# A change to a kernel

A Trainium2 kernel in raw Bass. Each change is traced through the code before it is run; then its result is given, and at the end why.

## The inputs

From the reference program:

~~~python
kernel_name = 'mk_sandwich_d1_jaxref_r4_36eee2'
~~~

The reference program's inputs, by name, type and shape:

~~~text
L0_attn_x: float32 [4, 1024, 512]
L0_attn_w_qkv: float32 [1536, 512]
L0_attn_b_qkv: float32 [1536]
L0_attn_w_out: float32 [512, 512]
L0_attn_b_out: float32 [512]
L0_ffn_gate_w: float32 [512, 1536]
L0_ffn_up_w: float32 [512, 1536]
L0_ffn_down_w: float32 [1536, 512]
L0_ffn_gate_scale: float32 [1536]
L0_ffn_up_scale: float32 [1536]
L0_ffn_down_scale: float32 [512]
~~~

## The kernel

This version passes the check below. Parts that the changes do not touch are left out, as marked.

~~~python
from contextlib import ExitStack
import numpy as np
import concourse.bass as bass
from concourse import mybir
F32 = mybir.dt.float32
F16 = mybir.dt.float16
U32 = mybir.dt.uint32
ALU = mybir.AluOpType
ACT = mybir.ActivationFunctionType
AX = mybir.AxisListType
P = 128
D = 512
KT = D // P
I = 1536
IT = I // P
H = 16
DH = D // H
HG = P // DH
TOK = 256
T = TOK // P
# ... lines 21 to 28 left out
def sandwich(nc, x, w_qkv_t, b_qk, b_v, w_out_t, b_out, gate_w, up_w, down_w, gate_s, up_s, down_s,
             mask_c, decay_q_c, decay_k_c, lam_c, eye_c, out):
    units = x.shape[0] // TOK
    per_seq = 1024 // TOK
    chunks = T * per_seq
    x_u = x.rearrange("(n t p) d -> n p t d", t=T, p=P)
    out_u = out.rearrange("(n t p) d -> n t p d", t=T, p=P)
    with ExitStack() as ctx:
        def sb(name, shape, dt=F32):
            return ctx.enter_context(nc.sbuf_tensor(name, shape, dt))
        def sem(name):
            return ctx.enter_context(nc.semaphore(name))
        dram_qk = nc.dram_tensor("dram_qk", [units, 2, 2, P, KT * TOK], F16, kind="Internal").ap()
        dram_kd = nc.dram_tensor("dram_kd", [units, 2, P, KT * TOK], F16, kind="Internal").ap()
        dram_v = nc.dram_tensor("dram_v", [units, T, P, 2 * D], F16, kind="Internal").ap()
        w_pool = sb("w_pool", [P, KT * 3 * D])
        w_halves = w_pool[:, :].bitcast(F16).rearrange("p (s k n) -> p s k n", s=2, k=KT)
        wqkv_hi, wqkv_lo = w_halves[:, 0], w_halves[:, 1]
        h_hl = w_pool[:, 0:3072].bitcast(F16).rearrange("p (s k t) -> p s k t", s=2, k=IT)
        sil = w_pool[:, 3072:3584].rearrange("p (j t) -> p j t", j=2)
        y2 = w_pool[:, 3584:4608].rearrange("p (t d) -> p t d", t=T)
        h32 = w_pool[:, 4608:5632].rearrange("p (i n) -> p i n", i=2)
        wout_hl = sb("wout_hl", [P, 2, KT, D], F16)
        gate_q = sb("gate_q", [P, KT, I], F16)
        up_q = sb("up_q", [P, KT, I], F16)
        down_q = sb("down_q", [P, IT, D], F16)
# ... lines 55 to 59 left out
        bv = sb("bv", [P, D])
        bo = sb("bo", [P, D])
        ds_t = sb("ds_t", [P, D])
        gs_t = sb("gs_t", [P, IT])
        us_t = sb("us_t", [P, IT])
# ... lines 65 to 67 left out
        eps_t = sb("eps_t", [P, 2, T])
        qk_hl = sb("qk_hl", [P, 2, 2 * KT, TOK], F16)
        q32 = sb("q32", [P, 2, 2, TOK])
        kd32 = sb("kd32", [P, KT, TOK])
        kd_hl = sb("kd_hl", [P, 2, KT, TOK], F16)
        v32 = sb("v32", [P, T, D])
        vv = sb("vv", [P, T, 2 * D], F16)
        att_pool = sb("att_pool", [P, KT * 3 * D])
        f_pool = sb("f_pool", [P, 8192])
        pr_hl = att_pool[:, 4096:KT * 3 * D].bitcast(F16).rearrange("p (s h c) -> p s h c", s=2, h=H)
# ... lines 78 to 80 left out
        kt_0 = sb("kt_0", [P, T, 2, D], F16)
        vva_0 = sb("vva_0", [P, T, 2 * D], F16)
# ... lines 83 to 87 left out
        qn_pool = sb("qn_pool", [P, 2 * KT * TOK])
# ... lines 89 to 96 left out
        x_first = f_magic[0][:, 0:KT * TOK].rearrange("p (k t) -> p k t", k=KT)
        p32 = sb("p32", [P, 2, D])
        o32 = sb("o32", [P, T, D])
        o_t = sb("o_t", [P, 2, KT, TOK], F16)
        o_scale = sb("o_scale", [P, 2, 5, T])
        xr = sb("xr", [P, 3, T, D])
        y32 = sb("y32", [P, T, D])
        hl_1 = sb("hl_1", [P, T, 2, D], F16)
        stats = sb("stats", [P, 4, T, 6])
        mv = sb("mv", [P, 4, T, 2])
        rstd = sb("rstd", [P, 4, 3, T])
        bank = [ctx.enter_context(nc.psum_tensor(f"bank{n}", [P, D], F32)) for n in range(6)]
        att = ctx.enter_context(nc.psum_tensor("att", [P, 2 * D], F32))
        b_gate, b_up = bank[0], bank[1]
        b_t = [bank[2][:, :], bank[3][:, :]]
        b_s = [bank[4], bank[5]]
        b_y = [att[:, 0:D], att[:, D:2 * D]]
# ... lines 114 to 138 left out
        v_spilled = [sem(f"v_spilled{t}") for t in range(T)]
        stored = [sem(f"stored{t}") for t in range(T)]
        qk_mm, v_mm, score_mm, carry_mm, state_mm, att_mm = (
            sem("qk_mm"), sem("v_mm"), sem("score_mm"), sem("carry_mm"), sem("state_mm"), sem("att_mm"))
        out_mm, gate_mm, up_mm, down_mm = sem("out_mm"), sem("gate_mm"), sem("up_mm"), sem("down_mm")
        x_hi_d, x_lo_d = sem("x_hi_d"), sem("x_lo_d")
        q_d, q_hi_d, q_lo_d = sem("q_d"), sem("q_hi_d"), sem("q_lo_d")
        k_hi_d, k_lo_d, kd_d, kd_hi_d, kd_lo_d = (
            sem("k_hi_d"), sem("k_lo_d"), sem("kd_d"), sem("kd_hi_d"), sem("kd_lo_d"))
        v_d, v_hi_d, v_lo_d = sem("v_d"), sem("v_hi_d"), sem("v_lo_d")
        p_d, p_hi_d, p_lo_d = sem("p_d"), sem("p_hi_d"), sem("p_lo_d")
        state_0, carry_d, state_dec, state_u, state_hi_d, state_lo_d = (
            sem("state_0"), sem("carry_d"), sem("state_dec"), sem("state_u"), sem("state_hi_d"), sem("state_lo_d"))
        o_half_d, o_d, o_max_d, o_exp_d, o_div_d, o_mul_d, o_hi_d, o_lo_d = (
# ... lines 153 to 158 stand in the diff
        mv_d = [sem(f"mv_d{n}") for n in range(4)]
        ve_d = [sem(f"ve_d{n}") for n in range(4)]
        pow_d = [sem(f"pow_d{n}") for n in range(4)]
        rs_d = [sem(f"rs_d{n}") for n in range(4)]
        nrm_d = [sem(f"nrm_d{n}") for n in range(4)]
        N_TAB, N_SCL = 3, 3
        LN_X, LN_Y, LN_X1, LN_Y2 = range(4)
        def at_least(engine, done, count):
            if count > 0:
                engine.wait_ge(done, count)
        def piece_in(n):
            w, k = (gate_w, up_w, down_w)[n // 4], n % 4
            if n < 8:
                return w[k * P:(k + 1) * P, :]
            return w[3 * k * P:3 * (k + 1) * P, :].rearrange("(c p) n -> p c n", p=P)
        def stage_for(n):
            return f_stage[n % 3] if n < 8 else f_stage[n % 3].rearrange("p (c n) -> p c n", n=D)
        def piece_out(n):
            if n < 8:
                return (gate_q, up_q)[n // 4][:, n % 4]
            return down_q[:, 3 * (n % 4):3 * (n % 4) + 3].rearrange("p c n -> p (c n)")
        UNIT_STEPS = {6: ((0, 0),), 7: ((0, 1),), 8: ((0, 2),), 9: ((0, 3),),
                      11: ((1, 0),), 12: ((1, 1), (1, 2)), 13: ((1, 3),)}
        def x_src(n):
            return xr[:, n % 2]
# ... lines 184 to 187 left out
        x_odd = xr[:, 2].rearrange("p t d -> p (t d)").bitcast(F16).rearrange("p (s k t) -> p s k t", s=2, k=KT)
# ... lines 189 to 193 left out
            return x_turned[n % 2], 32 * (n // 2 + 1)
        def qk_bank(n, i):
            if n < LEAD:
                return (b_t + b_y)[i]
            return (b_gate, b_up)[i % 2][:, :]
        def v_bank(n, t):
            return b_s[t][:, :] if n < LEAD else (b_gate, b_up)[t][:, :]
        def att_out(part):
            return att[:, :].rearrange("p (h s d) -> p h s d", s=2, d=DH)[:, :, part]
        def heads(g):
            return slice(HG * g, HG * (g + 1))
        def by_head(half):
            return half.rearrange("p (h c) -> p h c", h=HG)
        def over_d(table):
# ... lines 208 to 213 stand in the diff
            return slice(DH * j, DH * (j + 1))
        def has_carry(s, c):
            return (T * s + c) % chunks != 0
        def has_state(s, c):
            return (T * s + c) % chunks != chunks - 1
        def carries(s, c):
            n = T * s + c
            return n - (n + chunks - 1) // chunks
        def states(s, c):
            n = T * s + c
            return n - n // chunks
        block = ctx.enter_context(nc.Block())
        @block.sync
        def _(sp):
# ... lines 228 to 259 left out
            def spill_q(n):
                sp.wait_ge(q_lo_d, 2 * n + 2)
                for part in range(2):
                    sp.dma_start(dram_qk[n, 0, part], qk_hl[:, part, 0:KT].rearrange("p k t -> p (k t)")
                                 ).then_inc(q_spilled, 16)
            def spill_k(n):
                sp.wait_ge(k_lo_d, 2 * n + 2)
                for part in range(2):
                    sp.dma_start(dram_qk[n, 1, part], qk_hl[:, part, KT:2 * KT].rearrange("p k t -> p (k t)")
                                 ).then_inc(k_spilled, 16)
            def spill_kd(n):
                sp.wait_ge(kd_lo_d, 2 * n + 2)
                for part in range(2):
                    sp.dma_start(dram_kd[n, part], kd_hl[:, part].rearrange("p k t -> p (k t)")
# ... lines 274 to 293 left out
            def load_q(s):
                for part in range(2):
                    sp.dma_start(qn[:, s % 2, part].rearrange("p k t -> p (k t)"), dram_qk[s, 0, part]
# ... lines 297 to 317 left out
            def load_xr(s):
# ... lines 319 to 324 left out
                sp.dma_start(xr[:, s % 3], x_u[s]).then_inc(xr_in[s % 3], 16)
            def store(v, t):
                sp.wait_ge(fin_d, 2 * v + t + 1)
                sp.dma_start(out_u[v, t], y2[:, t]).then_inc(stored[t], 16)
# ... lines 329 to 347 left out
            for t, landed in enumerate((x_first_in, x_in[0])):
# ... lines 349 to 385 left out
            for s in range(2, units + 2):
                u, v = s - 1, s - 2
                if s == 2:
                    spill_v(units - 1)
                    spill_kd(units - 1)
                if v >= 1:
                    store(v - 1, 0)
                if s + 1 < units:
                    load_unit(s + 1)
                if v >= 1:
                    store(v - 1, 1)
                if s < units:
                    load_xr(s)
                if u < units:
                    turn_x1(u)
# ... lines 401 to 409 stand in the diff
                nc.scalar.activation(dst, src, ACT.Copy, scale=small[:, 11:12]).then_inc(w_hi_d, 1)
            def normalised(ln, dst, src, t):
                return nc.scalar.activation(dst, src, ACT.Identity, scale=rstd[:, ln, 0, t:t + 1],
                                            bias=rstd[:, ln, 1, t:t + 1])
            def x_normalise_tile(n, t):
                act.wait_ge(rs_d[LN_X], n + 2 if n else t + 1)
                normalised(LN_X, x_src(n)[:, t], x_src(n)[:, t], t).then_inc(nrm_d[LN_X], 1)
            def x_normalise(n):
                for t in range(T):
                    x_normalise_tile(n, t)
            def x_hi_tile(n, t):
                act.wait_ge(nrm_d[LN_X], 2 * n + t + 1)
                nc.scalar.copy(x_half(n)[:, t, 0], x_src(n)[:, t]).then_inc(x_hi_d, 1)
            def x_first_tile(t):
# ... lines 424 to 431 left out
            def q_hi(n, i):
# ... lines 433 to 436 left out
                for j in range(2):
                    o = 2 * i + j
                    ins = nc.scalar.activation(q32[:, i, j], qk_bank(n, i)[:, j * TOK:(j + 1) * TOK],
# ... lines 440 to 446 left out
            def k_hi(n, i):
                act.wait_ge(qk_mm, 4 * n + i + 1)
                at_least(act, k_spilled, 32 * n)
                for j in range(2):
                    o = 2 * i + j
                    ins = nc.scalar.activation(qk_hl[:, 0, o], qk_bank(n, i)[:, j * TOK:(j + 1) * TOK],
# ... lines 453 to 500 left out
            def y_normalise(u, t):
                act.wait_ge(rs_d[LN_Y], 2 * u + t + 1)
                normalised(LN_Y, y32[:, t], y32[:, t], t).then_inc(nrm_d[LN_Y], 1)
            def x1_hi(u, t):
                act.wait_ge(rs_d[LN_X1], 2 * u + t + 1)
                act.wait_ge(o_turned[t], 16 * (u + 1))
                normalised(LN_X1, y32[:, t], xr[:, u % 3, t], t).then_inc(nrm_d[LN_X1], 1)
                normalised(LN_X1, hl_1[:, t, 0], xr[:, u % 3, t], t).then_inc(x1_hi_d, 1)
            def y2_normalise(v, t):
                act.wait_ge(rs_d[LN_Y2], 2 * v + t + 1)
                normalised(LN_Y2, y2[:, t], y2[:, t], t).then_inc(nrm_d[LN_Y2], 1)
            def silu(v, i):
                act.wait_ge(gate_mm, 6 * v + i + 1)
                if i:
                    act.wait_ge(h_d, 6 * v + i)
                for j in range(2):
                    ins = nc.scalar.activation(sil[:, j], b_gate[:, j * TOK:(j + 1) * TOK], ACT.Silu,
                                               scale=gs_t[:, 2 * i + j:2 * i + j + 1])
                ins.then_inc(silu_d, 1)
            def h_hi(v, i):
                act.wait_ge(h_d, 6 * v + i + 1)
                nc.scalar.copy(h_hl[:, 0, 2 * i:2 * i + 2].rearrange("p k t -> p (k t)"),
# ... lines 523 to 526 left out
            nc.scalar.activation(small[:, 63:64], eps_t[:, 0, 0:1], ACT.Silu)
# ... lines 528 to 536 left out
            act.dma_start(ds_t[:, :], down_s).then_inc(scl_in, 16)
            act.wait_ge(w_scale_d, 1)
            for part in (1, 2, 0):
                for half in range(2):
                    w_hi(third(wqkv_hi, part, half), third(w_stage, part, half))
                if part == 1:
# ... lines 543 to 587 left out
                probs_hi(1, 0, 1)
                k_hi(n, 2)
                y_normalise(0, 1)
                k_hi(n, 3)
                x1_hi(0, 0)
                probs_hi(1, 1, 0)
                x1_hi(0, 1)
                probs_hi(1, 1, 1)
                state_hi(1, 1)
                kd_hi(n)
                v_hi(n)
                o_hi(1)
            def slot(s):
                n, u, v = s + LEAD, s - 1, s - 2
                attends, projects = s < units, u < units
# ... lines 603 to 608 stand in the diff
                if attends:
                    probs_hi(s, 0, 1)
                silu(v, 1)
                if v >= 1:
                    y2_normalise(v - 1, 1)
                h_hi(v, 1)
                if projects:
                    y_normalise(u, 0)
                silu(v, 2)
                if projects:
                    y_normalise(u, 1)
                h_hi(v, 2)
                silu(v, 3)
                if attends:
                    probs_hi(s, 1, 0)
                if projects:
                    x1_hi(u, 0)
                h_hi(v, 3)
                if attends:
                    probs_hi(s, 1, 1)
                silu(v, 4)
                if projects:
                    x1_hi(u, 1)
                h_hi(v, 4)
                silu(v, 5)
                if attends:
                    state_hi(s, 1)
# ... lines 636 to 647 stand in the diff
                pe.wait_ge(eps_d, 3)
                pe.wait_ge(row_sum_d, 1)
                nc.tensor.matmul(b_gate[:, 0:4], ones, row_sum[:, :], start=True, stop=True).then_inc(row_sum_mm, 1)
            def spread(out, col):
                return nc.tensor.matmul(out, small[:, col:col + 1].to_broadcast([P, P]), eye, start=True, stop=True)
            def spread_w_max():
                pe.wait_ge(w_max, 1)
                spread(b_gate[:, 0:P], 5).then_inc(w_max_all, 1)
            def spread_wout_max():
                pe.wait_ge(wout_max, 1)
                for n in range(3):
                    ins = spread(b_up[:, n * P:(n + 1) * P], 20 + n)
                ins.then_inc(wout_max_all, 1)
            def constant_products(count):
                for n in range(count):
                    nc.tensor.matmul(b_up[:, 0:2 * P], warm[:, 0:P], warm, start=True, stop=True)
            def turn_first(t):
                pe.wait_ge(nrm_d[LN_X], t + 1)
# ... lines 666 to 668 left out
            def project_first(o):
                for k in range(KT):
                    ins = nc.tensor.matmul(qk_bank(0, o // 2)[:, o % 2 * TOK:(o % 2 + 1) * TOK],
# ... lines 672 to 675 left out
            def project_qk(n, i):
# ... lines 677 to 689 left out
                for j in range(2):
                    o = 2 * i + j
                    for k in range(KT):
                        if n == 0 and i == 2 and j == 0 and k % 2 == 0:
                            pe.wait_ge(w_lo_d, k // 2 + 1)
                        for q, (a, b) in enumerate(((0, 0), (0, 1), (1, 0))):
                            ins = nc.tensor.matmul(qk_bank(n, i)[:, j * TOK:(j + 1) * TOK],
# ... lines 697 to 700 left out
            def project_v(n, t):
# ... lines 702 to 707 left out
                for k in range(KT):
                    for q, (a, b) in enumerate(((0, 0), (0, 1), (1, 0))):
                        ins = nc.tensor.matmul(v_bank(n, t), x_mov(n)[:, b, k, t * P:(t + 1) * P],
                                               (wqkv_hi, wqkv_lo)[a][:, k, 2 * D:3 * D],
# ... lines 712 to 725 left out
            def carry_and_state(s, c):
# ... lines 727 to 734 left out
                if has_carry(s, c):
                    pe.wait_ge(state_lo_d, states(s, c))
                    for g in range(KT):
                        for n, (a, b) in enumerate(((0, 0), (0, 1), (1, 0))):
# ... lines 739 to 742 left out
                if has_state(s, c):
                    v_halves = vva[s % 2][:, c].rearrange("p (h s d) -> p h s d", h=H, s=2)
                    k_cols = kt[s % 2][:, c].rearrange("t s (f g) -> t s g f", g=KT)
                    for g in range(KT):
                        for n, (a, b) in enumerate(((0, 0), (0, 1), (1, 0))):
# ... lines 748 to 767 left out
            def project(u, t):
# ... lines 769 to 773 left out
                for k in range(KT):
                    for n, (a, b) in enumerate(((0, 0), (0, 1), (1, 0))):
# ... lines 776 to 778 left out
            def gate_up(v, i):
                if i == 0:
                    pe.wait_ge(x1_turned, 32 * (v + 1))
                    if v:
                        pe.wait_ge(y2_d, 2 * v - 1)
# ... lines 784 to 787 left out
                for w, b, done in ((gate_q, b_gate, gate_mm), (up_q, b_up, up_mm)):
                    if done is up_mm:
                        if i:
                            pe.wait_ge(h_d, 6 * v + i)
                        else:
                            at_least(pe, y2_d, 2 * v)
                    for j in range(2):
                        o = 2 * i + j
                        for k in range(KT):
                            for part in range(2):
                                ins = nc.tensor.matmul(b[:, j * TOK:(j + 1) * TOK], w[:, k, o * P:(o + 1) * P],
                                                       x1_hl[:, v % 2, part, k], start=(k == 0 and part == 0),
                                                       stop=(k == KT - 1 and part == 1))
                    ins.then_inc(done, 1)
            def down(v, t, first, last):
                for k in range(first, last):
                    if t == 0 and k == 0:
                        pe.wait_ge(silu_d, 6 * v + 6)
                        pe.wait_ge(h_lo_d, 6 * v + 4)
                    elif t == 0 and k == IT - 4:
                        pe.wait_ge(h_lo_d, 6 * v + 5)
                    elif t == 0 and k == IT - 2:
                        pe.wait_ge(h_hi_d, 6 * v + 6)
                        pe.wait_ge(h_lo_d, 6 * v + 6)
                    elif t and k == 0:
                        pe.wait_ge(h_d, 6 * v + 6)
                    for part in range(2):
                        ins = nc.tensor.matmul((b_gate, b_up)[t][:, :], h_hl[:, part, k, t * P:(t + 1) * P],
                                               down_q[:, k], start=(k == 0 and part == 0),
# ... lines 817 to 822 stand in the diff
                if k:
                    project_qk(k, 0)
                    project_qk(k, 1)
                project_qk(k, 2)
                project_qk(k, 3)
                if k == 12:
                    sum_rows()
                project_v(k, 0)
                project_v(k, 1)
            def first_slot():
                scores(0, 0, 0)
                carry_and_state(0, 0)
                project_qk(LEAD, 0)
                scores(0, 0, 1)
                project_qk(LEAD, 1)
# ... lines 838 to 864 left out
            def slot(s):
# ... lines 866 to 877 left out
                gate_up(v, 2)
                if attends:
                    attend(s, 0)
                    scores(s, 1, 0)
                gate_up(v, 3)
                if attends:
                    scores(s, 1, 1)
                gate_up(v, 4)
                if attends:
                    carry_and_state(s, 1)
                gate_up(v, 5)
                if attends:
                    attend(s, 1)
                if projects:
                    for first, last in ((0, IT - 2), (IT - 2, IT)):
# ... lines 893 to 900 stand in the diff
            turn_first(0)
            constant_products(6)
            turn_first(1)
            constant_products(12)
            pe.wait_ge(x_first_d, 2)
            for k in range(KT):
                pe.wait_ge(w_in[k], 16)
            project_first(0)
            spread_w_max()
            project_first(1)
            project_first(2)
            project_first(3)
            for k in range(LEAD):
                ahead(k)
# ... lines 915 to 919 left out
        def _(pool):
            def inverse_std(ln, val, cols):
                nc.gpsimd.tensor_tensor(rstd[:, ln, 2, cols], mv[:, ln, cols, 1], eps_t[:, 0, cols],
                                        ALU.add).then_inc(ve_d[ln], 1)
                pool.wait_ge(ve_d[ln], val)
                nc.gpsimd.tensor_tensor(rstd[:, ln, 0, cols], rstd[:, ln, 2, cols], eps_t[:, 1, cols],
                                        ALU.pow).then_inc(pow_d[ln], 1)
                pool.wait_ge(pow_d[ln], val)
                for t in range(T)[cols]:
                    ins = nc.gpsimd.tensor_scalar(rstd[:, ln, 1, t:t + 1], mv[:, ln, t, 0:1], -1.0,
                                                  rstd[:, ln, 0, t:t + 1], ALU.mult, ALU.mult)
                ins.then_inc(rs_d[ln], 1)
            def inverse_std_x(n):
                pool.wait_ge(mv_d[LN_X], 2 * n + 2)
                at_least(pool, nrm_d[LN_X], 2 * n)
                inverse_std(LN_X, n + 2, slice(0, T))
            def inverse_std_first(t):
                pool.wait_ge(mv_d[LN_X], t + 1)
                inverse_std(LN_X, t + 1, slice(t, t + 1))
            def inverse_std_of(ln, u, t):
                pool.wait_ge(mv_d[ln], 2 * u + t + 1)
                at_least(pool, x1_hi_d if ln == LN_X1 else nrm_d[ln], 2 * (u - 1) + t + 1)
                inverse_std(ln, 2 * u + t + 1, slice(t, t + 1))
            def x_lo(n):
                for t in range(T):
                    pool.wait_ge(x_hi_d, 2 * n + t + 1)
                    nc.gpsimd.tensor_tensor(x_half(n)[:, t, 1], x_src(n)[:, t], x_half(n)[:, t, 0], ALU.subtract
                                            ).then_inc(x_lo_d, 1)
            def q_lo(n, i):
                pool.wait_ge(q_hi_d, 2 * n + i + 1)
                nc.gpsimd.tensor_tensor(qk_hl[:, 1, 2 * i:2 * i + 2].rearrange("p k t -> p (k t)"),
                                        q32[:, i].rearrange("p k t -> p (k t)"),
                                        qk_hl[:, 0, 2 * i:2 * i + 2].rearrange("p k t -> p (k t)"),
                                        ALU.subtract).then_inc(q_lo_d, 1)
            def kd_lo_half(n, i):
                pool.wait_ge(kd_hi_d, 2 * n + i + 1)
                nc.gpsimd.tensor_tensor(kd_hl[:, 1, 2 * i:2 * i + 2].rearrange("p k t -> p (k t)"),
                                        kd32[:, 2 * i:2 * i + 2].rearrange("p k t -> p (k t)"),
                                        kd_hl[:, 0, 2 * i:2 * i + 2].rearrange("p k t -> p (k t)"),
                                        ALU.subtract).then_inc(kd_lo_d, 1)
# ... lines 960 to 962 left out
            def v_lo(n):
                for t in range(T):
                    pool.wait_ge(v_hi_d, 2 * n + t + 1)
                    halves = vv[:, t].rearrange("p (h s d) -> p h s d", h=H, s=2)
                    nc.gpsimd.tensor_tensor(halves[:, :, 1], v32[:, t].rearrange("p (h d) -> p h d", h=H),
                                            halves[:, :, 0], ALU.subtract).then_inc(v_lo_d, 1)
            def state_decay(s, c):
# ... lines 970 to 972 left out
                if has_carry(s, c):
                    nc.gpsimd.tensor_tensor(state_d[:, :], state[:, :], over_e(lam[:, :]), ALU.mult
# ... lines 975 to 977 left out
            def probs_lo_block(s, c, g):
                pool.wait_ge(p_hi_d, 8 * s + 4 * c + g + 1)
                nc.gpsimd.tensor_tensor(pr_hl[:, 1, heads(g)], by_head(p32[:, g % 2]),
                                        pr_hl[:, 0, heads(g)], ALU.subtract).then_inc(p_lo_d, 1)
            def probs_lo(s, c, half):
                for g in range(2 * half, 2 * half + 2):
                    probs_lo_block(s, c, g)
            def residual(u, t):
                pool.wait_ge(nrm_d[LN_Y], 2 * u + t + 1)
                pool.wait_ge(xr_in[u % 3], 16 * (u // 3 + 1))
                nc.gpsimd.tensor_tensor(xr[:, u % 3, t], xr[:, u % 3, t], y32[:, t], ALU.add).then_inc(x1_d, 1)
            def x1_lo(u, t):
                pool.wait_ge(x1_hi_d, 2 * u + t + 1)
                nc.gpsimd.tensor_tensor(hl_1[:, t, 1], y32[:, t], hl_1[:, t, 0], ALU.subtract).then_inc(x1_lo_d, 1)
            def h_lo(v, i):
                pool.wait_ge(h_hi_d, 6 * v + i + 1)
# ... lines 994 to 999 stand in the diff
            nc.gpsimd.memset(eps_t[:, 0, :], EPS).then_inc(eps_d, 1)
            nc.gpsimd.memset(eps_t[:, 1, :], -0.5).then_inc(eps_d, 1)
            nc.gpsimd.memset(ones, 1.0).then_inc(eps_d, 1)
            nc.gpsimd.memset(state_hl[:, :], 0.0).then_inc(state_0, 1)
            pool.wait_ge(eps_d, 3)
            for t in range(T):
                inverse_std_first(t)
            x_lo(0)
            inverse_std_x(1)
            x_lo(1)
            def ahead(k):
                if k + 2 < units:
                    inverse_std_x(k + 2)
                if k:
# ... lines 1014 to 1019 left out
                if k == 12:
                    pool.wait_ge(norms_d, 2)
                    nc.gpsimd.tensor_tensor(small[:, 51:52], small[:, 50:51], eps_t[:, 1, 0:1], ALU.pow
# ... lines 1023 to 1040 left out
            def second_slot():
# ... lines 1042 to 1046 left out
                inverse_std_of(LN_Y, 0, 0)
                residual(0, 0)
                probs_lo_block(1, 0, 2)
                inverse_std_of(LN_Y, 0, 1)
                probs_lo_block(1, 0, 3)
                residual(0, 1)
                inverse_std_of(LN_X1, 0, 0)
                state_decay(1, 1)
                inverse_std_of(LN_X1, 0, 1)
# ... lines 1056 to 1059 left out
            def slot(s):
# ... lines 1061 to 1070 left out
                if v >= 1:
                    inverse_std_of(LN_Y2, v - 1, 1)
                if attends:
                    probs_lo(s, 0, 1)
                if v >= 1:
                    final(v - 1, 1)
                h_lo(v, 1)
                if projects:
                    inverse_std_of(LN_Y, u, 0)
                    inverse_std_of(LN_Y, u, 1)
# ... lines 1081 to 1083 left out
                if projects:
                    inverse_std_of(LN_X1, u, 0)
                if attends:
                    state_decay(s, 1)
                    probs_lo(s, 1, 0)
                if projects:
                    inverse_std_of(LN_X1, u, 1)
                    x1_lo(u, 0)
                h_lo(v, 3)
                if attends:
                    probs_lo(s, 1, 1)
                if projects:
                    x1_lo(u, 1)
                h_lo(v, 4)
                h_lo(v, 5)
                inverse_std_of(LN_Y2, v, 0)
                final(v, 0)
            first_slot()
# ... lines 1102 to 1109 stand in the diff
            def link(ins):
                links[0] += 1
                ins.then_inc(chain, 1)
                dve.wait_ge(chain, links[0])
            def col(a, n=1):
                return small[:, a:a + n]
            def power_of_two(dst, src, low, high):
                link(nc.vector.tensor_scalar(dst.bitcast(U32), src.bitcast(U32), EXPONENT, None, ALU.bitwise_and))
                link(nc.vector.tensor_scalar(dst, dst, low, high, ALU.max, ALU.min))
            def prepare_qkv():
                dve.wait_ge(bias_in, 16)
                link(nc.vector.tensor_reduce(col(7), bqk[:, :], AX.X, ALU.max, apply_absolute_value=True))
                nc.vector.tensor_scalar(col(4), col(7), 1.0 / 256.0, None, ALU.mult)
                for k in range(KT):
                    dve.wait_ge(w_in[k], 16)
# ... lines 1125 to 1130 left out
                link(nc.vector.tensor_reduce(col(6), b_gate[:, 0:P], AX.X, ALU.max))
                power_of_two(col(9), col(6), 2.0 ** -30, 2.0 ** 35)
                link(nc.vector.tensor_scalar(col(10), col(9), 2.0 ** -5, None, ALU.mult))
                nc.vector.reciprocal(col(11), col(10)).then_inc(w_scale_d, 1)
                dve.wait_ge(w_scale_d, 1)
                link(nc.vector.tensor_scalar(bqk[:, :], bqk[:, :], col(11), None, ALU.mult))
                for n, part in enumerate((1, 2, 0)):
                    for half in range(2):
                        w_lo(2 * n + half, third(wqkv_lo, part, half), third(wqkv_hi, part, half),
                             third(w_stage, part, half))
                dve.wait_ge(bv_in, 16)
                link(nc.vector.tensor_scalar(bv[:, :], bv[:, :], col(11), None, ALU.mult))
                link(nc.vector.tensor_tensor(col(12), col(10), col(10), ALU.mult))
                link(nc.vector.scalar_tensor_tensor(out=col(13), in0=col(12), scalar=2.0 ** P_SHIFT, in1=col(10),
                                                    op0=ALU.mult, op1=ALU.mult))
            def w_lo(n, lo, hi, src):
                dve.wait_ge(w_hi_d, n + 1)
                nc.vector.scalar_tensor_tensor(out=lo, in0=src, scalar=col(11), in1=hi, op0=ALU.mult,
                                               op1=ALU.subtract).then_inc(w_lo_d, 1)
            def magic(n):
# ... lines 1151 to 1157 left out
                nc.vector.tensor_scalar(buf, buf, E4M3_TINY, E4M3_MAGIC, ALU.max, ALU.mult).then_inc(f_magic_d, 1)
            def rounded_sum(n):
                dve.wait_ge(f_magic_d, n + 1)
                nc.vector.tensor_tensor(f_stage[n % 3], f_stage[n % 3], f_magic[n % 2], ALU.add).then_inc(f_sum_d, 1)
            def rounded(n):
                dve.wait_ge(f_sum_d, n + 1)
                nc.vector.tensor_tensor(piece_out(n), f_stage[n % 3], f_magic[n % 2], ALU.subtract
# ... lines 1165 to 1172 left out
            def scale_wout():
                dve.wait_ge(wout_max_all, 1)
                link(nc.vector.tensor_reduce(col(36, 3), b_up[:, 0:3 * P].rearrange("p (n q) -> p n q", n=3), AX.X,
                                             ALU.max))
                power_of_two(col(16), col(36), 2.0 ** -60, 2.0 ** 100)
                link(nc.vector.tensor_scalar(col(17), col(16), 2.0 ** -13, None, ALU.mult))
                nc.vector.tensor_tensor(col(13), col(13), col(17), ALU.mult)
                nc.vector.reciprocal(col(18), col(17)).then_inc(wout_scale_d, 1)
                dve.wait_ge(wout_scale_d, 1)
            def split_wout():
                dve.wait_ge(wout_hi_d, 1)
                nc.vector.scalar_tensor_tensor(out=wout_hl[:, 1], in0=wout_stage, scalar=col(18),
                                               in1=wout_hl[:, 0], op0=ALU.mult, op1=ALU.subtract
# ... lines 1186 to 1191 left out
            def row_sums():
                dve.wait_ge(row_max_d, 12)
                link(nc.vector.tensor_reduce(col(24), row_max[:, :], AX.X, ALU.max))
                link(nc.vector.tensor_scalar(col(25), col(24), E4M3_OVER, 0.0, ALU.mult, ALU.mult))
                link(nc.vector.tensor_tensor(row_max[:, 0:8], row_max[:, 0:8], row_max[:, 0:8], ALU.mult))
                link(nc.vector.tensor_reduce(row_sum[:, 0:2], row_max[:, 0:8].rearrange("p (w k) -> p w k", w=2), AX.X,
                                             ALU.add))
                nc.vector.tensor_scalar(row_sum[:, 2:4], row_sum[:, 0:2], 0.0, col(25), ALU.mult, ALU.add
                                        ).then_inc(row_sum_d, 1)
            def norms():
                dve.wait_ge(row_sum_mm, 1)
                nc.vector.tensor_scalar(col(26, 4), b_gate[:, 0:4], 1.0, None, ALU.mult).then_inc(norms_d, 1)
                dve.wait_ge(norms_d, 1)
                link(nc.vector.tensor_scalar(col(24), col(26), 2.0 ** -60, None, ALU.add))
                nc.vector.tensor_scalar(col(50), col(27), 2.0 ** -60, col(24), ALU.add, ALU.mult).then_inc(norms_d, 1)
            def scale_h():
                dve.wait_ge(root_d, 1)
                link(nc.vector.reciprocal(col(52), col(51)))
                link(nc.vector.tensor_tensor(col(53), col(37), col(38), ALU.mult))
                link(nc.vector.scalar_tensor_tensor(out=col(54), in0=col(52), scalar=float(D), in1=col(53),
                                                    op0=ALU.mult, op1=ALU.mult))
                power_of_two(col(55), col(54), 2.0 ** -60, 2.0 ** 100)
                link(nc.vector.tensor_scalar(col(56), col(55), 2.0 ** -14, None, ALU.mult))
                link(nc.vector.reciprocal(col(57), col(56)))
                nc.vector.tensor_scalar(us_t[:, :], us_t[:, :], col(57), None, ALU.mult)
                link(nc.vector.tensor_scalar(ds_t[:, :], ds_t[:, :], col(56), col(28), ALU.mult, ALU.add))
            def moments(ln, val, src, t):
                nc.vector.bn_stats(stats[:, ln, t], src).then_inc(bn_d[ln], 1)
                dve.wait_ge(bn_d[ln], val)
                if ln == LN_X:
                    at_least(dve, rs_d[ln], (val - 1) // 2 + 1 if val > T else 0)
                else:
                    at_least(dve, rs_d[ln], val - T)
                nc.vector.bn_aggr(mv[:, ln, t], stats[:, ln, t]).then_inc(mv_d[ln], 1)
# ... lines 1226 to 1229 left out
            def k_lo(n, i):
# ... lines 1231 to 1236 left out
                for j in range(2):
                    o = 2 * i + j
                    half = qk_bank(n, i)[:, j * TOK:(j + 1) * TOK]
                    ins = nc.vector.scalar_tensor_tensor(
                        out=kd32[:, o - KT].rearrange("p (t c) -> p t c", t=T),
                        in0=half.rearrange("p (t c) -> p t c", t=T), scalar=bqk[:, o:o + 1],
                        in1=decay_k[:, o - KT].unsqueeze(1).to_broadcast([P, T, P]), op0=ALU.add, op1=ALU.mult)
                ins.then_inc(kd_d, 1)
                for j in range(2):
                    o = 2 * i + j
                    ins = nc.vector.scalar_tensor_tensor(out=qk_hl[:, 1, o], in0=qk_bank(n, i)[:, j * TOK:(j + 1) * TOK],
                                                         scalar=bqk[:, o:o + 1], in1=qk_hl[:, 0, o],
                                                         op0=ALU.add, op1=ALU.subtract)
                ins.then_inc(k_lo_d, 1)
            def v_sum(n, t):
                dve.wait_ge(v_mm, 2 * n + t + 1)
                at_least(dve, v_lo_d, 2 * (n - 1) + t + 1)
                nc.vector.tensor_tensor(v32[:, t], v_bank(n, t), bv[:, :], ALU.add).then_inc(v_d, 1)
            def masked(s, c, half):
                for g in range(2 * half, 2 * half + 2):
                    dve.wait_ge(score_mm, 8 * s + 4 * c + g + 1)
                    at_least(dve, p_lo_d, 8 * s + 4 * c + g - 1)
                    nc.vector.tensor_tensor(by_head(p32[:, g % 2]), by_head(b_s[g % 2][:, :]),
                                            mask[:, heads(g)], ALU.mult).then_inc(p_d, 1)
            def o_heads(c):
                return o32[:, c].rearrange("p (h d) -> p h d", d=DH)
            def carry_and_state(s, c):
                if has_carry(s, c):
                    dve.wait_ge(carry_mm, carries(s, c) + 1)
                    at_least(dve, o_lo_d, 2 * s)
                    nc.vector.tensor_tensor(o_heads(c), b_t[0].rearrange("p (h d) -> p h d", d=DH),
                                            over_d(decay_q[:, :]), ALU.mult).then_inc(carry_d, 1)
                if has_state(s, c):
# ... lines 1270 to 1273 left out
                    for j in range(HG):
                        r = strip(j)
                        ins = nc.vector.tensor_tensor(
                            state[r], b_t[1][r, :].rearrange("p (g n) -> p g n", g=KT)[:, :, r],
                            state_d[r], ALU.add)
                    ins.then_inc(state_u, 1)
            def state_lo(s, c):
# ... lines 1281 to 1283 left out
                for j in range(HG):
                    r = strip(j)
                    ins = nc.vector.scalar_tensor_tensor(out=state_hl[r, 1, :, r], in0=state[r],
                                                         scalar=2.0 ** -STATE_SHIFT, in1=state_hl[r, 0, :, r],
                                                         op0=ALU.mult, op1=ALU.subtract)
                ins.then_inc(state_lo_d, 1)
            def out_sum(s, c):
                n = 2 * s + c + 1
                dve.wait_ge(att_mm, n)
                if has_carry(s, c):
                    dve.wait_ge(carry_d, carries(s, c) + 1)
                    ins = nc.vector.tensor_tensor(o_heads(c), att_out(0), o_heads(c), ALU.add)
                else:
                    at_least(dve, o_lo_d, 2 * s)
                    ins = nc.vector.tensor_scalar(o_heads(c), att_out(0), 1.0, None, ALU.mult)
                ins.then_inc(o_half_d, 1)
                dve.wait_ge(o_half_d, n)
                nc.vector.tensor_tensor(o_heads(c), att_out(1), o_heads(c), ALU.add).then_inc(o_d, 1)
# ... lines 1302 to 1305 left out
            def scale_o(s, tiles, val):
# ... lines 1307 to 1310 left out
                dve.wait_ge(o_exp_d, val)
                nc.vector.tensor_scalar(sc[:, 2], sc[:, 1], 2.0 ** -60, 2.0 ** -14, ALU.max, ALU.mult
                                        ).then_inc(o_div_d, 1)
                dve.wait_ge(o_div_d, val)
                nc.vector.tensor_scalar(sc[:, 4], sc[:, 2], col(13), None, ALU.mult)
                nc.vector.reciprocal(sc[:, 3], sc[:, 2]).then_inc(o_mul_d, 1)
            def o_lo_tile(s, c):
                dve.wait_ge(o_hi_d, 2 * s + c + 1)
                nc.vector.scalar_tensor_tensor(out=hl_1[:, c, 1], in0=o32[:, c],
                                               scalar=o_scale[:, s % 2, 3, c:c + 1], in1=hl_1[:, c, 0],
                                               op0=ALU.mult, op1=ALU.subtract).then_inc(o_lo_d, 1)
# ... lines 1322 to 1324 left out
            def y_moments(u, t):
                dve.wait_ge(out_mm, 2 * u + t + 1)
                at_least(dve, x1_lo_d, 2 * (u - 1) + t + 1)
                nc.vector.scalar_tensor_tensor(out=y32[:, t], in0=b_y[t], scalar=o_scale[:, u % 2, 4, t:t + 1],
                                               in1=bo[:, :], op0=ALU.mult, op1=ALU.add).then_inc(y_d, 1)
                dve.wait_ge(y_d, 2 * u + t + 1)
                moments(LN_Y, 2 * u + t + 1, y32[:, t], t)
            def x1_moments(u, t):
                dve.wait_ge(x1_d, 2 * u + t + 1)
                moments(LN_X1, 2 * u + t + 1, xr[:, u % 3, t], t)
            def product(v, i):
                dve.wait_ge(up_mm, 6 * v + i + 1)
                dve.wait_ge(silu_d, 6 * v + i + 1)
                if i >= 2:
                    dve.wait_ge(h_lo_d, 6 * v + i - 1)
                for j in range(2):
                    ins = nc.vector.scalar_tensor_tensor(out=h32[:, i % 2, j * TOK:(j + 1) * TOK],
                                                         in0=b_up[:, j * TOK:(j + 1) * TOK],
                                                         scalar=us_t[:, 2 * i + j:2 * i + j + 1], in1=sil[:, j],
                                                         op0=ALU.mult, op1=ALU.mult)
                ins.then_inc(h_d, 1)
            def y2_scale(v, t):
                dve.wait_ge(down_mm, 2 * v + t + 1)
# ... lines 1348 to 1353 stand in the diff
            for t, landed in enumerate((x_first_in, x_in[0])):
                dve.wait_ge(landed, 16)
                moments(LN_X, t + 1, x_src(0)[:, t], t)
            prepare_qkv()
            def ahead(k):
                if k + 2 < units:
                    moments_x(k + 2)
                if k < 12:
                    magic(k)
                    rounded_sum(k)
                if k == 1:
                    limits()
                if k == 3:
                    scale_wout()
                if k == 5:
# ... lines 1369 to 1387 left out
            def first_slot():
# ... lines 1389 to 1398 left out
                scale_o(0, slice(0, 1), 1)
# ... lines 1400 to 1405 left out
                scale_o(0, slice(1, T), T)
# ... lines 1407 to 1409 left out
            def second_slot():
# ... lines 1411 to 1430 left out
                scale_o(1, slice(0, T), 3)
                o_lo(1)
            def slot(s):
# ... lines 1434 to 1439 left out
                if v >= 1:
                    y2_moments(v - 1, 1)
# ... lines 1442 to 1461 left out
                if attends:
                    carry_and_state(s, 1)
                product(v, 5)
                if attends:
                    out_sum(s, 1)
                    o_max(s, 1)
                    scale_o(s, slice(0, T), s + 2)
                    state_lo(s, 1)
                    o_lo(s)
                y2_scale(v, 0)
                if v < units - 1:
                    y2_scale(v, 1)
                y2_moments(v, 0)
            first_slot()
# ... lines 1476 to 1483 stand in the diff
    lam = np.exp(-slopes).astype(np.float64)
    pos = np.arange(P, dtype=np.float64)
    diff = pos[None, :] - pos[:, None]
    mask = np.where(diff[:, None, :] >= 0, lam[None, :, None] ** np.maximum(diff, 0.0)[:, None, :], 0.0)
    shift = np.ceil(np.log2(49152.0 ** 2 / (1 - lam) / 65504.0))
    def rows(a):
        return a.reshape(H // HG, HG).repeat(DH, axis=1).T
    return {
        "mask_c": mask * 2.0 ** -P_SHIFT,
        "decay_q_c": lam[None, :] ** (pos[:, None] + 1) * 2.0 ** (shift[None, :] - P_SHIFT),
        "decay_k_c": rows(lam)[:, :, None] ** (P - 1 - pos) * rows(2.0 ** (STATE_SHIFT - shift))[:, :, None],
        "lam_c": rows(lam ** P),
        "eye_c": np.eye(P),
    }
def kernel(L0_attn_x, L0_attn_w_qkv, L0_attn_b_qkv, L0_attn_w_out, L0_attn_b_out, L0_ffn_gate_w, L0_ffn_up_w,
# ... lines 1499 to 1507 left out
    laid = {
        "x": x.reshape(-1, D),
        "w_qkv_t": np.asarray(L0_attn_w_qkv).T,
        "b_qk": columns(b_qkv),
        "b_v": rows(b_qkv[2 * D:]),
# ... lines 1513 to 1528 left out
    args["out"] = nc.dram_tensor("out_x", (x.shape[0] * x.shape[1], D), F32, kind="ExternalOutput").ap()
# ... lines 1530 to 1532 left out
~~~

## The check

Each version is built for the chip and then run in the instruction-level simulator with its race detector on. The run must end, and the outputs must be finite and agree with the reference within bounds. A version can fail by a data race, a semaphore race, a deadlock, NaN or inf, wrong values, a read of memory that it has not written, or a refusal by the build. The simulator fills memory that was never written with NaN and refuses most reads of bytes that still belong to an earlier tile.

## Change 1, to the kernel above

~~~diff
--- before.py
+++ after.py
@@ -153,6 +153,7 @@
             sem("o_half_d"), sem("o_d"), sem("o_max_d"), sem("o_exp_d"), sem("o_div_d"), sem("o_mul_d"),
             sem("o_hi_d"), sem("o_lo_d"))
         y_d, x1_d, x1_hi_d, x1_lo_d = sem("y_d"), sem("x1_d"), sem("x1_hi_d"), sem("x1_lo_d")
+        centred_d, last_d = sem("centred_d"), sem("last_d")
         silu_d, h_d, h_hi_d, h_lo_d, y2_d, fin_d = (
             sem("silu_d"), sem("h_d"), sem("h_hi_d"), sem("h_lo_d"), sem("y2_d"), sem("fin_d"))
         bn_d = [sem(f"bn_d{n}") for n in range(4)]
@@ -208,6 +209,9 @@
             return table.unsqueeze(2).to_broadcast([P, H, DH])
         def over_e(table):
             return table.unsqueeze(2).to_broadcast([P, KT, DH])
+        last_tile = out_u[units - 1, T - 1]
+        def cols(h):
+            return slice(h * D // 2, (h + 1) * D // 2)
         def third(w, part, half):
             return w[:, 2 * half:2 * half + 2, part * D:(part + 1) * D]
         def strip(j):
@@ -401,9 +405,10 @@
                 if s < units:
                     turn_o(s)
             store(units - 1, 0)
-            store(units - 1, 1)
-            for t in range(T):
-                sp.wait_ge(stored[t], 16 * units)
+            sp.wait_ge(last_d, 2)
+            sp.dma_start(last_tile[:, cols(1)], y2[:, 1, cols(1)]).then_inc(stored[1], 16)
+            sp.wait_ge(stored[0], 16 * units)
+            sp.wait_ge(stored[1], 16 * (units + 1))
         @block.scalar
         def _(act):
             def w_hi(dst, src):
@@ -603,6 +608,8 @@
                 if attends:
                     probs_hi(s, 0, 0)
                 silu(v, 0)
+                if v == units - 1:
+                    y2_normalise(v - 1, 0)
                 if attends:
                     state_hi(s, 0)
                 h_hi(v, 0)
@@ -636,12 +643,14 @@
                 h_hi(v, 5)
                 if attends:
                     o_hi(s)
-                y2_normalise(v, 0)
+                if v != units - 2:
+                    y2_normalise(v, 0)
             first_slot()
             second_slot()
             for s in range(2, units + 2):
                 slot(s)
-            y2_normalise(units - 1, 1)
+            act.wait_ge(last_d, 1)
+            act.dma_start(last_tile[:, cols(0)], y2[:, 1, cols(0)]).then_inc(stored[1], 16)
         @block.tensor
         def _(pe):
             def sum_rows():
@@ -817,6 +826,14 @@
                                                stop=(k == IT - 1 and part == 1))
                 if last == IT:
                     ins.then_inc(down_mm, 1)
+            def down_by_halves(v):
+                pe.wait_ge(h_d, 6 * v + 6)
+                for h in range(2):
+                    for k in range(IT):
+                        for part in range(2):
+                            ins = nc.tensor.matmul(b_up[:, cols(h)], h_hl[:, part, k, P:TOK], down_q[:, k, cols(h)],
+                                                   start=(k == 0 and part == 0), stop=(k == IT - 1 and part == 1))
+                    ins.then_inc(down_mm, 1)
             def ahead(k):
                 if k == 3:
                     spread_wout_max()
@@ -893,8 +910,8 @@
                         for t in range(T):
                             down(v, t, first, last)
                 else:
-                    for t in range(T):
-                        down(v, t, 0, IT)
+                    down(v, 0, 0, IT)
+                    down_by_halves(v)
             pe.wait_ge(eps_d, 3)
             constant_products(40)
             pe.wait_ge(eye_in, 16)
@@ -994,6 +1011,12 @@
                 nc.gpsimd.tensor_tensor(h_hl[:, 1, 2 * i:2 * i + 2].rearrange("p k t -> p (k t)"), h32[:, i % 2],
                                         h_hl[:, 0, 2 * i:2 * i + 2].rearrange("p k t -> p (k t)"),
                                         ALU.subtract).then_inc(h_lo_d, 1)
+            def last_root(val):
+                nc.gpsimd.tensor_tensor(rstd[:, LN_Y2, 2, 1:2], mv[:, LN_Y2, 1:2, 1], eps_t[:, 0, 1:2],
+                                        ALU.add).then_inc(ve_d[LN_Y2], 1)
+                pool.wait_ge(ve_d[LN_Y2], val)
+                nc.gpsimd.tensor_tensor(rstd[:, LN_Y2, 0, 1:2], rstd[:, LN_Y2, 2, 1:2], eps_t[:, 1, 1:2],
+                                        ALU.pow).then_inc(pow_d[LN_Y2], 1)
             def final(v, t):
                 pool.wait_ge(nrm_d[LN_Y2], 2 * v + t + 1)
                 nc.gpsimd.tensor_tensor(y2[:, t], xr[:, v % 3, t], y2[:, t], ALU.add).then_inc(fin_d, 1)
@@ -1102,8 +1125,9 @@
             second_slot()
             for s in range(2, units + 2):
                 slot(s)
-            inverse_std_of(LN_Y2, units - 1, 1)
-            final(units - 1, 1)
+            pool.wait_ge(mv_d[LN_Y2], 2 * units)
+            pool.wait_ge(nrm_d[LN_Y2], 2 * units - 2)
+            last_root(2 * units)
         @block.vector
         def _(dve):
             links = [0]
@@ -1348,6 +1372,24 @@
                 at_least(dve, stored[t], 16 * v)
                 nc.vector.tensor_tensor(y2[:, t], (b_gate, b_up)[t][:, :], ds_t[:, :], ALU.mult
                                         ).then_inc(y2_d, 1)
+            def last_part(h):
+                dve.wait_ge(down_mm, 2 * units + h)
+                nc.vector.tensor_tensor(y2[:, 1, cols(h)], b_up[:, cols(h)], ds_t[:, cols(h)], ALU.mult).then_inc(y2_d, 1)
+                dve.wait_ge(y2_d, 2 * units + h)
+                nc.vector.bn_stats(stats[:, LN_Y, h], y2[:, 1, cols(h)]).then_inc(bn_d[LN_Y2], 1)
+            def last_tile_out():
+                dve.wait_ge(bn_d[LN_Y2], 2 * units + 1)
+                dve.wait_ge(rs_d[LN_Y2], 2 * units - 2)
+                nc.vector.bn_aggr(mv[:, LN_Y2, 1], stats[:, LN_Y]).then_inc(mv_d[LN_Y2], 1)
+                dve.wait_ge(mv_d[LN_Y2], 2 * units)
+                nc.vector.tensor_scalar(y2[:, 1], y2[:, 1], mv[:, LN_Y2, 1, 0:1], None, ALU.subtract).then_inc(centred_d, 1)
+                dve.wait_ge(centred_d, 1)
+                dve.wait_ge(pow_d[LN_Y2], 2 * units)
+                for h in range(2):
+                    nc.vector.scalar_tensor_tensor(out=y2[:, 1, cols(h)], in0=y2[:, 1, cols(h)],
+                                                   scalar=rstd[:, LN_Y2, 0, 1:2],
+                                                   in1=xr[:, (units - 1) % 3, 1, cols(h)], op0=ALU.mult, op1=ALU.add
+                                                   ).then_inc(last_d, 1)
             def y2_moments(v, t):
                 dve.wait_ge(y2_d, 2 * v + t + 1)
                 moments(LN_Y2, 2 * v + t + 1, y2[:, t], t)
@@ -1476,8 +1518,11 @@
             second_slot()
             for s in range(2, units + 2):
                 slot(s)
-            y2_scale(units - 1, 1)
-            y2_moments(units - 1, 1)
+            dve.wait_ge(stored[1], 16 * (units - 1))
+            dve.wait_ge(mv_d[LN_Y], 2 * units)
+            for h in range(2):
+                last_part(h)
+            last_tile_out()
 def constants():
     first = 2.0 ** (-2.0 ** (-(np.log2(H) - 3)))
     slopes = np.array([first ** (i + 1) for i in range(H)], dtype=np.float32)
~~~

### Trace

1. The hunks in order.
   - Semaphores `centred_d`, `last_d` are added.
   - `last_tile` and `cols(h)` are added; cols(0)=0:256, cols(1)=256:512.
   - SP drops `store(units - 1, 1)`, stores column half 1 after `last_d` 2, and ends on `stored[0]` 16·units and `stored[1]` 16·(units+1).
   - ACT moves `y2_normalise(units-2, 0)` to after `silu(units-1, 0)`.
   - ACT replaces the last normalise by a DMA of half 0 after `last_d` 1.
   - PE gets `down_by_halves`: b_up in two column halves, `down_mm` incremented after each.
   - The last PE slot calls `down(v, 0, 0, IT)` and `down_by_halves(v)`.
   - Pool gets `last_root`, which replaces the last inverse and `final`.
   - DVE gets `last_part` and `last_tile_out`: b_up, y2[:,1], stats[LN_Y], mv and rstd of LN_Y2, and xr.
   - The DVE tail replaces `y2_scale` and `y2_moments` of the last tile.

2. SP counts. Take U for units. `stored[1]` receives 16 from each v=0..U-2, so 16(U-1), then 16 from ACT and 16 from SP: 16(U+1). The final wait equals the full total, so no partial combination can meet it. The DVE wait `stored[1], 16 * (units - 1)` comes before either new DMA can start, because both wait for `last_d`, which DVE increments later. The value there can only come from completed earlier stores. No trouble in these counts.

3. The moved normalise: could it close a cycle? In slot s=U (v=U-2), Pool ends with `final(v, 0)`, which needs `nrm_d[LN_Y2]` 2(U-2)+1. ACT now supplies it in slot U+1 after `silu(U-1, 0)`, which waits for gate_mm 6(U-1)+1. PE's `gate_up(U-1, 0)` waits for x1_turned 32U and for y2_d up to 2(U-1)-1 before the gate products. The x1 for u=U-1 comes from Pool's `x1_lo(u, 1)`, which stands before `final(v, 0)`, and from SP's `turn_x1(u)` in slot U, before SP reaches `store(U-2, 0)`. The y2_d increments come from DVE's `y2_scale(U-2, ·)` at the end of its slot, and their `stored` waits concern tiles of U-3. Nothing printed in that chain requires `final(U-2, 0)`. The order of nrm_d increments stays t=0 of U-2, then t=1 of U-2, since the moved call precedes `y2_normalise(v - 1, 1)`. The cycle does not form on the printed lines.

4. The table for that moved call: rstd[LN_Y2, :, 0] is rewritten by `inverse_std_of(LN_Y2, U-1, 0)`, which waits for nrm_d 2(U-2)+1, the moved increment. y2[:,0] is rewritten by `y2_scale(U-1, 0)` after stored[0] 16(U-1), which follows `final` and its store. Both are ordered.

5. PE, `down_by_halves(U-1)`. Its wait is h_d 6(U-1)+6, so `product(v, 5)` has finished reading b_up. The h_hl operands are covered by the h_hi_d and h_lo_d waits inside `down(v, 0, 0, IT)` on the same queue. Half 0 is a closed accumulation: start at k=0, part 0 and stop at k=11, part 1. Half 1's start clears the written bits of the whole 2 KiB bank but not the data, as the Trainium skill's PSUM page states. Half 0 receives no further accumulation, so its values remain correct.

6. down_mm values: after t=0 of U-1 the count is 2U-1; after half 0 it is 2U; after half 1 it is 2U+1. DVE runs
   `dve.wait_ge(down_mm, 2 * units + h)`, so h=0 passes at 2U and h=1 at 2U+1. Each value has one meaning.

7. Who else is in the bank when h=0 passes? `bank[n]` is `[P, D]` F32: 512·4 = 2048 bytes, one bank, and b_up is bank[1]. At down_mm=2U, PE continues without any wait into h=1: 12·2 = 24 matmuls, each writing b_up[:, 256:512] on all 128 partitions. DVE meanwhile executes `tensor_tensor(y2[:, 1, cols(0)], b_up[:, cols(0)], ds_t..., ALU.mult)`. Is there any line between them? `down_by_halves` has only its opening h_d wait, and `last_part(0)` waits only for half 0. Neither orders the DVE read against the second half's writes.

8. Does the disjointness of columns close it? The Trainium skill's PSUM page says that a TensorE write and a VectorE read in the same bank and 32-partition quadrant collide even at different addresses; disjoint columns were measured to raise `PSUM_COLLISION`, and the hardware does not stall one side. Here all four quadrants are shared. It does not close.

9. Could timing always separate them? 24 matmuls of N=256 at about 107 ns warm take about 2.6 µs. DVE's preceding work, `y2_scale(U-1, 0)` and its moments on b_gate data, starts after down_mm 2U-1 and can run under half 0's own 2.6 µs. DVE is then waiting when the count reaches 2U, and its read starts inside half 1's stream. The overlap is the evident purpose of the split and is the ordinary schedule.

10. DVE statistics. y2_d: `y2_scale(U-1, 0)` gives 2U-1, the parts give 2U and 2U+1, matching the waits. bn_d[LN_Y2]: `y2_moments(U-1, 0)` gives 2U-1, the parts 2U and 2U+1; the wait for 2U+1 matches. stats[LN_Y] is reused after mv_d[LN_Y] 2U, so its last bn_aggr has completed. `bn_aggr` takes two groups of 6, both written. mv[LN_Y2,1] is overwritten after rs_d[LN_Y2] 2U-2, the end of Pool's reads for U-2. These hold.

11. Pool's `last_root(2U)`: ve_d and pow_d stood at 2U-1 after tile (U-1,0), so waits on 2U are exact. nrm_d 2U-2 protects rstd column 1 from ACT's last reader. Operands are SBUF only, legal for Pool. DVE waits for pow_d 2U before reading rstd.

12. Final formula: (y − mean)·rstd + xr equals the former normalise followed by `final`. xr[:, (U-1)%3, 1] was last written by `residual`, and DVE has already waited for x1_d in `x1_moments`. `centred_d` orders the in-place subtraction. DMA halves follow last_d 1 and 2, incremented in DVE order, and touch disjoint columns.

13. Weighing: counts, values and progress hold throughout the tail. The one open place is step 7, where PE writes b_up columns 256:512 while DVE reads columns 0:256 of the same bank, with nothing ordering them. The forecast is a reported PSUM bank conflict in the last tile, before any output comparison.

Verdict before the run: it fails with a data race (chance of passing: 12 in 100).

### Result

The version failed with a data race.

~~~text
PsumBankConflict: PSUM bank conflict (core 0): DVE READ(bank1) and the earlier PE WRITE(bank1) both use PSUM bank 1, partitions 0-31, and nothing orders them: the earlier instruction is PE instruction #8411 and engine DVE is only synchronized with PE instructions through #8391.
Prior Instruction I-12320 :  PE Matmult out=[dt.float32@bank1_set+256:[[512, 128], [1, 256]]] in=[dt.float16@down_q_set+4864:[[6144, 128], [1, 256]], dt.float16@w_pool_set+5504:[[12288, 128], [1, 128]]] start_tensor_calc=False stop_tensor_calc=False tile_size=(128, 128) tile_position=(0, 0) 
Current Instruction I-17088 : DVE TensorTensor wait:S[down_mm]>=32 out=[dt.float32@w_pool_set+4096:[[6144, 128], [1, 256]]] in=[dt.float32@bank1_set:[[512, 128], [1, 256]], dt.float32@ds_t_set:[[512, 128], [1, 256]]] op=AluOpType.mult  update:S[y2_d]++1
~~~

## Trying a fix

Trace steps 7 and 8 found this: DVE's half-0 product, released by `down_mm` at 32, reads bank 1 while PE #8411 writes bank 1 from offset 256, and DVE is synchronized only through #8391. Half 1 needs its own bank; idle `b_s[0]` keeps the overlap.

~~~diff
--- before.py
+++ after.py
@@ -832,5 +832,5 @@
                     for k in range(IT):
                         for part in range(2):
-                            ins = nc.tensor.matmul(b_up[:, cols(h)], h_hl[:, part, k, P:TOK], down_q[:, k, cols(h)],
+                            ins = nc.tensor.matmul((b_up, b_s[0])[h][:, cols(h)], h_hl[:, part, k, P:TOK], down_q[:, k, cols(h)],
                                                    start=(k == 0 and part == 0), stop=(k == IT - 1 and part == 1))
                     ins.then_inc(down_mm, 1)
@@ -1375,5 +1375,6 @@
             def last_part(h):
                 dve.wait_ge(down_mm, 2 * units + h)
-                nc.vector.tensor_tensor(y2[:, 1, cols(h)], b_up[:, cols(h)], ds_t[:, cols(h)], ALU.mult).then_inc(y2_d, 1)
+                nc.vector.tensor_tensor(y2[:, 1, cols(h)], (b_up, b_s[0])[h][:, cols(h)], ds_t[:, cols(h)],
+                                        ALU.mult).then_inc(y2_d, 1)
                 dve.wait_ge(y2_d, 2 * units + h)
                 nc.vector.bn_stats(stats[:, LN_Y, h], y2[:, 1, cols(h)]).then_inc(bn_d[LN_Y2], 1)
~~~

Half 1 goes to bank 4, so DVE reads bank 1 after its last PE write, and bank 4 only after `down_mm` reaches its final count. The last printed reads of `b_s[0]`, in `masked`, precede on DVE the `h_d` increment that PE awaits. No count, column or allocation changes. The remaining risks are a left-out use of bank 4 in the last slots and a second fault hidden in the DVE, Pool or DMA tail; the printed counts there agree, so a pass is likely. Chance of passing: 88 in 100.

The patched version passed the check.

The run confirms that moving half 1 to `b_s[0]` removes the conflict and that the rest of the tail passes; the patched version was not run on a chip. It cures the fault: the two halves no longer share a bank, and no wait is added, so PE may still fill half 1 while DVE reads half 0. That `b_s[0]` is idle in the last slot rested partly on left-out lines; the run found no conflict there.

## Why change 1 failed

The deciding rule is in the Trainium skill's PSUM page: a TensorE write and a VectorE read in one bank and quadrant collide even at disjoint columns. In the kernel before the change, `down(v, 1, 0, IT)` incremented `down_mm` once, after all its writes to the bank, and DVE read the bank only then.

By that page a chip whose accesses overlap would be harmed too: error 1004 and mostly wrong read data. That was not run.

The trace in hindsight. Step 7 decided it, by finding no line between the half-1 writes and the DVE read; step 8 refused disjoint columns as a defence on the skill page's measurement. The failing run confirms step 7. Step 9's question of timing is not what the report rests on, and its durations were not tested. The cycle check in step 3 rests partly on left-out lines of `gate_up`, `turn_x1` and the slots. The progress and value claims of steps 10 to 12 were not settled by the failing run; the patched version keeps those parts of the tail and passed.

To carry over. When a matmul output is split into column halves so that VectorE can read the first half early, check that the second half's writes go to another PSUM bank or are ordered against the read. Then check that the new bank's earlier reader has finished.
